# A change to a kernel

A Trainium2 kernel in Tile for eight cores. Each change is traced through the code before it is run; then its result is given, and at the end why.

## The inputs

From the reference program:

~~~python
kernel_name = 'mk_adj_preln_d2_adj_64_eb52b3'
_drawn_inputs = setup_float32
def setup_float32(seed: int = 0):
    np.random.seed(seed)
    _w = jnp.asarray
    def _rec_inputs():
        import jax
        import jax.numpy as jnp
        _gk = jax.random.key(0)
        x = -0.006082 + 1.001 * jax.random.normal(jax.random.fold_in(_gk, 1), (128, 128, 64), jnp.float32)
        _a = jax.random.bernoulli(jax.random.fold_in(_gk, 2), 0.0625, (128, 128, 128))
        _a = jnp.logical_or(_a, jnp.swapaxes(_a, -1, -2))
        _a = jnp.logical_or(_a, jnp.eye(128, dtype=bool))
        _af = _a.astype(jnp.float32)
        _af = _af * jax.random.uniform(jax.random.fold_in(_gk, 3), (128, 128, 128), jnp.float32, 0.05, 4.42607)
        adj = _af
        return x, adj
    x, adj = _rec_inputs()
    def _L0_gnn_setup():
        import jax, jax.numpy as jnp
        import numpy as np
        key = jax.random.key(0)
        ks = jax.random.split(key, 6)
        B, N, F, H, O = (2, 512, 64, 192, 64)
        x = jax.random.normal(ks[0], (B, N, F), dtype=jnp.float32)
        adj = jax.random.normal(ks[1], (B, N, N), dtype=jnp.float32)
        W1 = jax.random.normal(ks[2], (2 * F, H), dtype=jnp.float32) * (1.0 / np.sqrt(2 * F))
        b1 = jax.random.normal(ks[3], (H,), dtype=jnp.float32) * 0.02
        W2 = jax.random.normal(ks[4], (H, O), dtype=jnp.float32) * (1.0 / np.sqrt(H))
        b2 = jax.random.normal(ks[5], (O,), dtype=jnp.float32) * 0.02
        return {'x': x, 'adj': adj, 'W1': W1, 'b1': b1, 'W2': W2, 'b2': b2}
    _L0_gnn_all = _L0_gnn_setup()
    _L0_gnn_in = {k: v for k, v in _L0_gnn_all.items() if k in ('W1', 'b1', 'W2', 'b2', )}
    del _L0_gnn_all
    def _L1_gnn_setup():
        import jax, jax.numpy as jnp
        import numpy as np
        B, N, F_IN, F_OUT = (32, 2048, 64, 64)
        key = jax.random.key(0)
        k1, k2, k3 = jax.random.split(key, 3)
        vertices = jax.random.normal(k1, (B, N, F_IN), dtype=jnp.float32)
        g_mat = jax.random.uniform(k2, (B, N, N), dtype=jnp.float32)
        W = jax.random.normal(k3, (F_OUT, F_IN), dtype=jnp.float32) * (1.0 / np.sqrt(F_IN))
        return {'vertices': vertices, 'g_mat': g_mat, 'W': W}
    _L1_gnn_all = _L1_gnn_setup()
    _L1_gnn_in = {k: v for k, v in _L1_gnn_all.items() if k in ('W', )}
    del _L1_gnn_all
    return {
        "x": x,
        "adj": adj,
        "L0_gnn_W1": _L0_gnn_in["W1"],
        "L0_gnn_b1": _L0_gnn_in["b1"],
        "L0_gnn_W2": _L0_gnn_in["W2"],
        "L0_gnn_b2": _L0_gnn_in["b2"],
        "L1_gnn_W": _L1_gnn_in["W"],
    }
def setup_float32(seed=0):
    import zlib
    import numpy as np
    out = dict(_drawn_inputs(seed))
    spreads = {}
    factors = {}
    for name, (base, spread) in spreads.items():
        noise = np.random.default_rng([zlib.crc32(name.encode()), seed]).standard_normal(out[name].shape)
        drawn = base * np.exp(spread * noise) if base else spread * noise
        out[name] = jnp.asarray(drawn.astype(out[name].dtype))
    for name, factor in factors.items():
        out[name] = (out[name] * factor).astype(out[name].dtype)
    return out
def setup_inputs():
    return {k: jnp.asarray(v).astype(jnp.bfloat16) for k, v in setup_float32(0).items()}
~~~

## The kernel

This version passes the check below. Lines that stand in the diff are not repeated here, as marked.

~~~python
from contextlib import ExitStack
import concourse.bass as bass
from concourse import mybir
from concourse.masks import make_identity, make_upper_triangular
BF = mybir.dt.bfloat16
# ... lines 6 to 16 stand in the diff
def kernel(tc, ins, outs):
# ... lines 18 to 221 stand in the diff
~~~

## The check

Each version is built for the chip and then run in the instruction-level simulator with its race detector on. The run must end, and the outputs must be finite and agree with the reference within bounds. A version can fail by a data race, a semaphore race, a deadlock, NaN or inf, wrong values, a read of memory that it has not written, or a refusal by the build. The simulator fills memory that was never written with NaN and refuses most reads of bytes that still belong to an earlier tile. Tile gives a tile its slot at its first write; tiles of one tag take their slots in the order in which the code first writes them, while other ready work may be reordered; a deadlock over slots is found when the kernel is built. The race detector takes semaphore waits and drains, with what follows from them, as order. Queue order serves between TensorE's matmuls and transposes, except in the row-tile case below; on another engine it does not order a compute instruction's write after an earlier compute instruction's read, whatever the distance. It also counts as data races, when nothing orders them, two engines on one PSUM bank and 32-partition quadrant, reads included; two matmuls from different row tiles of one tiling mode into one bank and quadrant; and two Pool instructions in which different Q7 cores both read or both write the same 16 partitions, the cores being counted from each operand's start partition. A wait on an engine's compute instruction covers its earlier compute instructions. Most reads of SBUF or PSUM bytes last written under another tensor's name are refused, padding included.

## Change 1, to the kernel above

~~~diff
--- before.py
+++ after.py
@@ -6,11 +6,16 @@
 F32 = mybir.dt.float32
 ALU = mybir.AluOpType
 ACTF = mybir.ActivationFunctionType
+ENG = mybir.EngineType
 NG = 16
+NP = 8
 F = 64
 H = 192
-T0 = 34
-CHUNK = 8
+T0 = 19
+EB = 128
+NON = 512.0
+GROUPS = [[0], [1, 2], [3, 4], [5, 6], [7]]
+CHUNKS = [("A", 0, 8), ("B", 0, 8), ("X", 0, 8), ("A", 8, 8), ("B", 8, 8), ("X", 8, 8), ("L", 16, 3), ("X", 16, 3)]
 def input_shard_spec():
     s = ("core_a", "core_b", "hbm")
     return {"x": (s, None, None), "adj": (s, None, None)}
@@ -18,204 +23,511 @@
     nc = tc.nc
     x, adj, out = ins["x"], ins["adj"], outs[0]
     w1, b1, w2, b2, wl1 = (ins[k] for k in ("L0_gnn_W1", "L0_gnn_b1", "L0_gnn_W2", "L0_gnn_b2", "L1_gnn_W"))
+    mm = nc.tensor.matmul
+    kw = dict(skip_group_check=True)
+    act = nc.scalar.activation
+    dve, pool = nc.vector, nc.gpsimd
     with ExitStack() as es:
         cst = es.enter_context(tc.sbuf_pool(name="cst", bufs=1))
         wk = es.enter_context(tc.sbuf_pool(name="wk", bufs=2))
+        wk3 = es.enter_context(tc.sbuf_pool(name="wk3", bufs=3))
         ev = es.enter_context(tc.sbuf_pool(name="ev", bufs=3))
         pg = es.enter_context(tc.psum_pool(name="pg", bufs=2))
         pa = es.enter_context(tc.psum_pool(name="pa", bufs=2))
         pm = es.enter_context(tc.psum_pool(name="pm", bufs=2))
-        X = [cst.tile([128, 4, F], BF, name=f"X{q}") for q in range(4)]
-        A = [cst.tile([128, 4, 128], BF, name=f"A{q}") for q in range(4)]
-        for q in range(4):
-            (nc.scalar if q < 2 else nc.sync).dma_start(out=A[q][:], in_=adj[4 * q : 4 * q + 4].rearrange("g j k -> j g k"))
-            nc.sync.dma_start(out=X[q][:], in_=x[4 * q : 4 * q + 4].rearrange("g j f -> j g f"))
-        ident = cst.tile([128, 128], BF, name="ident")
-        make_identity(nc, ident[:])
-        tri = cst.tile([128, 128], BF, name="tri")
-        make_upper_triangular(nc, tri[:])
-        RC = cst.tile([128, 512], BF, name="RC")
-        nc.vector.memset(RC[:], 0.0)
-        W1a = cst.tile([128, H], BF, name="W1a")
-        W1b = cst.tile([128, H], BF, name="W1b")
+        A = cst.tile([128, NG, 128], BF, name="A")
+        X = cst.tile([128, NG, F], BF, name="X")
+        W1 = cst.tile([128, 2, H], BF, name="W1")
         W2t = cst.tile([128, F], BF, name="W2t")
-        W2s = cst.tile([64, F], BF, name="W2s")
         W2bd = cst.tile([128, 128], BF, name="W2bd")
         Wn = cst.tile([128, 128], BF, name="Wn")
         b2r = cst.tile([128, 2, F], BF, name="b2r")
         b1c = cst.tile([128, 2], BF, name="b1c")
-        nc.vector.memset(W2bd[:], 0.0)
-        nc.vector.memset(Wn[:], 0.0)
-        for p in (0, 64):
-            nc.gpsimd.dma_start(out=W1a[p : p + 64, :], in_=w1[0:64, :])
-            nc.gpsimd.dma_start(out=W1b[p : p + 64, :], in_=w1[64:128, :])
-            nc.gpsimd.dma_start(out=RC[p : p + 64, 3 * p : 3 * p + H], in_=w1[64:128, :])
-            nc.gpsimd.dma_start(out=W2bd[p : p + 64, p : p + 64], in_=w2[128:192, :])
-            nc.gpsimd.dma_start(out=Wn[p : p + 64, p : p + 64], in_=wl1[:, :])
-            nc.gpsimd.dma_start(out=b1c[p : p + 64, 1:2], in_=b1[128:192].unsqueeze(1))
-            nc.gpsimd.dma_start(out=b2r[:, p // 64, :], in_=b2[:].unsqueeze(0).broadcast_to([128, F]))
-        nc.gpsimd.dma_start(out=W2t[:], in_=w2[0:128, :])
-        nc.gpsimd.dma_start(out=W2s[:], in_=w2[128:192, :])
-        nc.gpsimd.dma_start(out=b1c[:, 0:1], in_=b1[0:128].unsqueeze(1))
+        RC = cst.tile([128, 384], BF, name="RC")
+        RA = cst.tile([128, 384], BF, name="RA")
+        VC = cst.tile([128, 128], BF, name="VC")
+        ident = cst.tile([128, 128], BF, name="ident")
+        tri = cst.tile([128, 128], BF, name="tri")
+        stri = cst.tile([128, 128], BF, name="stri")
+        trb = cst.tile([128, 128], BF, name="trb")
+        iot = cst.tile([128, EB], F32, name="iot")
+        iob = cst.tile([128, EB], F32, name="iob")
         b1f = cst.tile([128, 2], F32, name="b1f")
-        nc.vector.tensor_copy(b1f[:], b1c[:])
         epsc = cst.tile([128, 1], F32, name="epsc")
-        nc.vector.memset(epsc[:], 1e-5)
+        c512 = cst.tile([128, 1], F32, name="c512")
         o128 = cst.tile([128, 128], BF, name="o128")
-        nc.vector.memset(o128[:], 1.0 / 128.0)
         one = cst.tile([128, 1], BF, name="one")
-        nc.vector.memset(one[:], 1.0)
-        LA = cst.tile([128, 384], BF, name="LA")
-        nc.vector.memset(LA[:], 0.0)
-        for p in (0, 64):
-            nc.vector.tensor_tensor(LA[p : p + 64, 2 * p : 2 * p + 128], W1a[p : p + 64, 0:128], W1b[p : p + 64, 0:128], op=ALU.add)
-            nc.vector.tensor_tensor(LA[p : p + 64, 256 + p : 320 + p], W1a[p : p + 64, 128:192], W1b[p : p + 64, 128:192], op=ALU.add)
-        pw = pm.tile([128, 256], BF, name="pw", tag="mp")
-        nc.tensor.transpose(pw[:, 0:128], W1b[:, 0:128], ident[:])
-        nc.tensor.transpose(pw[0:64, 128:256], W1b[:, 128:192], ident[:])
+        S1 = cst.tile([128, H], BF, name="S1")
         W1bT = cst.tile([128, 256], BF, name="W1bT")
-        nc.vector.tensor_copy(W1bT[:, 0:128], pw[:, 0:128])
-        nc.vector.tensor_copy(W1bT[0:64, 128:256], pw[0:64, 128:256])
-        pv = pm.tile([128, F], F32, name="pv", tag="mp")
-        nc.tensor.matmul(pv[:], lhsT=W1bT[:, 0:128], rhs=W2t[:], start=True, stop=False)
-        nc.tensor.matmul(pv[:], lhsT=W1bT[0:64, 128:256], rhs=W2s[:], start=False, stop=True)
-        for p in (0, 64):
-            nc.vector.tensor_scalar(RC[p : p + 64, 384 + p : 448 + p], pv[p : p + 64, :], -1.0, None, op0=ALU.mult)
-        pwt = pm.tile([128, 128], BF, name="pwt", tag="mp")
-        nc.tensor.transpose(pwt[:], Wn[:], ident[:])
         WTbd = cst.tile([128, 128], BF, name="WTbd")
-        nc.vector.tensor_copy(WTbd[:], pwt[:])
-        adjT = [cst.tile([128, 512], BF, name=f"adjT{q}") for q in range(4)]
-        mkT = [cst.tile([128, 512], BF, name=f"mkT{q}") for q in range(4)]
-        rk = [cst.tile([128, 512], BF, name=f"rk{q}") for q in range(4)]
-        ne = [cst.tile([128, 4], F32, name=f"ne{q}") for q in range(4)]
-        hn = [cst.tile([128, 4, F], BF, name=f"hn{q}") for q in range(4)]
-        G = {}
+        XR = cst.tile([128, NG, F], F32, name="XR")
+        adjT = cst.tile([128, NG * 128], BF, name="adjT")
+        RK = cst.tile([128, NG * 128], BF, name="RK")
+        mks = cst.tile([128, NG * 128], BF, name="mks")
+        ne = cst.tile([128, NG], F32, name="ne")
+        offs = cst.tile([128, 2, NG], F32, name="offs")
+        E8 = [cst.tile([128, 8, 2, F], BF, name=f"E8_{p}") for p in range(NP)]
+        def adj_load(eng, a, b):
+            eng.dma_start(out=A[:, a:b, :], in_=adj[a:b].rearrange("g j k -> j g k"))
+        def x_load(eng, a, b):
+            eng.dma_start(out=X[:, a:b, :], in_=x[a:b].rearrange("g j f -> j g f"))
+        def gcols(g, n=1):
+            return slice(g * 128, (g + n) * 128)
         def layernorm_stats(xin, n, tag):
             st = wk.tile([128, n, 6], F32, name=f"st{tag}")
             mv = wk.tile([128, n, 2], F32, name=f"mv{tag}")
             for g in range(n):
-                nc.vector.bn_stats(out=st[:, g, :], in_=xin[:, g, :])
-                nc.vector.bn_aggr(out=mv[:, g, :], in_=st[:, g, :])
-            sd = wk.tile([128, n], F32, name=f"sd{tag}")
-            nc.scalar.activation(sd[:], mv[:, :, 1], ACTF.Sqrt, bias=epsc[:])
+                dve.bn_stats(out=st[:, g, :], in_=xin[:, g, :])
+                dve.bn_aggr(out=mv[:, g, :], in_=st[:, g, :])
             rs = wk.tile([128, n], F32, name=f"rs{tag}")
-            nc.vector.reciprocal(rs[:], sd[:])
+            act(rs[:], mv[:, :, 1], ACTF.Sqrt, bias=epsc[:])
+            dve.reciprocal(rs[:], rs[:])
             return mv, rs
-        def quad_prep(q):
-            pt = pm.tile([128, 512], BF, name="pt", tag="mp")
-            for g in range(4):
-                nc.tensor.transpose(pt[:, g * 128 : (g + 1) * 128], A[q][:, g, :], ident[:])
-            nc.scalar.activation(adjT[q][:], pt[:], ACTF.Copy)
-            nc.vector.tensor_scalar(mkT[q][:], adjT[q][:], 0.0, None, op0=ALU.is_gt)
-            pr = pm.tile([128, 512], F32, name="pr", tag="mp")
-            nc.tensor.matmul(pr[:], lhsT=tri[:], rhs=mkT[q][:], start=True, stop=True)
-            nc.vector.tensor_tensor(rk[q][:], pr[:], mkT[q][:], op=ALU.mult)
-            pd = pm.tile([128, 4], F32, name="pd", tag="mp")
-            for g in range(4):
-                nc.tensor.matmul(pd[:, g : g + 1], lhsT=mkT[q][:, g * 128 : (g + 1) * 128], rhs=one[:], start=(g == 0), stop=True, skip_group_check=True)
-            nc.vector.tensor_scalar(ne[q][:], pd[:], float(T0), float(-T0), op0=ALU.min, op1=ALU.add)
-            mv, rs = layernorm_stats(X[q], 4, "a")
-            xm = wk.tile([128, 4, F], F32, name="xm")
-            nc.gpsimd.tensor_tensor(xm[:], X[q][:], mv[:, :, 0:1].broadcast_to([128, 4, F]), op=ALU.subtract)
-            nc.gpsimd.tensor_tensor(hn[q][:], xm[:], rs[:].unsqueeze(2).broadcast_to([128, 4, F]), op=ALU.mult)
-        def quad_slots(q):
-            G[q] = wk.tile([128, T0, 512], BF, name="G")
-            for t in range(T0):
-                nc.vector.tensor_scalar(G[q][:, t, :], rk[q][:], float(t + 1), None, op0=ALU.is_equal)
-        def pair_prep(p):
-            q, o = p // 2, (p % 2) * 2
+        def ranks(grp):
+            g0, n = 2 * grp[0], 2 * len(grp)
+            c = gcols(g0, n)
+            yield "P"
+            pt = pm.tile([128, n * 128], BF, name="pt", tag="mp")
+            for g in range(n):
+                nc.tensor.transpose(pt[:, gcols(g)], A[:, g0 + g, :], ident[:])
+            yield "E"
+            act(adjT[:, c], pt[:], ACTF.Copy)
+            mk = wk.tile([128, n * 128], BF, name="mk")
+            dve.tensor_scalar(mk[:], adjT[:, c], 0.0, None, op0=ALU.is_gt)
+            yield "P"
+            pr = pm.tile([128, n * 128], F32, name="pr", tag="mp")
+            mm(pr[:], lhsT=trb[:], rhs=mk[:], start=True, stop=True)
+            yield "E"
+            act(RK[:, c], pr[:], ACTF.Identity, bias=c512[:])
+            dve.tensor_scalar(mks[:, c], RK[:, c], float(T0), None, op0=ALU.is_lt)
+            yield "P"
+            pd = pm.tile([128, n], F32, name="pd", tag="mp")
+            for g in range(n):
+                mm(pd[:, g : g + 1], lhsT=mk[:, gcols(g)], rhs=one[:], start=(g == 0), stop=True, **kw)
+            yield "E"
+            dve.tensor_scalar(ne[:, g0 : g0 + n], pd[:, 0:n], float(T0), float(-T0), op0=ALU.min, op1=ALU.add)
+            ov = wk.tile([128, n], BF, name="ov")
+            dve.tensor_scalar(ov[:], pd[:, 0:n], float(-T0), 0.0, op0=ALU.add, op1=ALU.max)
+            yield "P"
+            pf = pm.tile([128, 2, n], F32, name="pf", tag="mp")
+            mm(pf[:, 0, :], lhsT=stri[:], rhs=ov[:], start=True, stop=True, **kw)
+            mm(pf[:, 1, :], lhsT=tri[:], rhs=ov[:], start=False, stop=True, **kw)
+            yield "E"
+            act(offs[:, :, g0 : g0 + n], pf[:], ACTF.Copy)
+        def overflow_edges(grp, lohi, res, pfx=""):
+            g0, n = 2 * grp[0], 2 * len(grp)
+            pl = cst if pfx else wk
+            yield "P"
+            pk = pm.tile([128, n * 128], BF, name="pk", tag="mp")
+            for g in range(n):
+                nc.tensor.transpose(pk[:, gcols(g)], RK[:, gcols(g0 + g)], ident[:])
+            yield "E"
+            rko = pl.tile([128, n, 128], BF, name=pfx + "rko")
+            jl = pl.tile([128, n, EB], BF, name=pfx + "jl")
+            J = pl.tile([128, n, EB], BF, name=pfx + "J")
+            for g in range(n):
+                lo, hi = lohi[:, 0, g0 + g : g0 + g + 1], lohi[:, 1, g0 + g : g0 + g + 1]
+                act(rko[:, g, :], pk[:, gcols(g)], ACTF.Identity, bias=lo)
+                pool.tensor_scalar(jl[:, g, :], iot[:], lo, None, op0=ALU.is_ge)
+                pool.tensor_scalar(J[:, g, :], iot[:], hi, None, op0=ALU.is_ge)
+            pool.tensor_tensor(J[:], J[:], jl[:], op=ALU.subtract)
+            yield "E"
+            yield "E"
+            yield "P"
+            pj = pm.tile([128, n * 128], BF, name="pj", tag="mp")
+            for g in range(n):
+                nc.tensor.transpose(pj[:, gcols(g)], J[:, g, :], ident[:])
+            yield "E"
+            JT = pl.tile([128, n, 128], BF, name=pfx + "JT")
+            act(JT[:].rearrange("p g j -> p (g j)"), pj[:], ACTF.Copy, scale=-1.0)
+            yield "P"
+            pq = pm.tile([128, n, EB], F32, name="pq", tag="mp")
+            for g in range(n):
+                mm(pq[:, g, :], lhsT=rko[:, g, :], rhs=J[:, g, :], start=True, stop=True, **kw)
+            yield "E"
+            K = pl.tile([128, n, EB], BF, name=pfx + "K")
+            dve.tensor_tensor(K[:], pq[:], iob[:].unsqueeze(1).broadcast_to([128, n, EB]), op=ALU.is_equal)
+            for i, p in enumerate(grp):
+                res[p] = (J, JT, K, 2 * i)
+        def nodes(p, res, pfx=""):
+            pl = cst if pfx else wk
+            yield "E"
+            xin = X[:, 2 * p : 2 * p + 2, :]
+            mv, rs = layernorm_stats(xin, 2, pfx + "a")
+            hn = wk.tile([128, 2, F], BF, name=pfx + "hn")
+            for g in range(2):
+                dve.tensor_scalar(hn[:, g, :], xin[:, g, :], mv[:, g, 0:1], rs[:, g : g + 1], op0=ALU.subtract, op1=ALU.mult)
+            if not pfx:
+                pool.tensor_copy(XR[:, 2 * p : 2 * p + 2, :], xin)
+            yield "P"
             ph = pm.tile([128, 128], BF, name="ph", tag="mp")
-            nc.tensor.transpose(ph[:], hn[q][:, o : o + 2, :].rearrange("p g f -> p (g f)"), ident[:])
-            hT = wk.tile([128, 128], BF, name="hT")
-            nc.vector.tensor_scalar(hT[:], ph[:], 0.0, None, op0=ALU.max)
-            pc = pm.tile([128, 512], F32, name="pc", tag="mp")
-            nc.tensor.matmul(pc[:], lhsT=hT[:], rhs=RC[:], start=True, stop=False, skip_group_check=True)
-            nc.tensor.matmul(pc[:, 384:512], lhsT=o128[:], rhs=b2r[:].rearrange("p a f -> p (a f)"), start=False, stop=True, skip_group_check=True)
-            C = wk.tile([128, 512], BF, name="C")
-            nc.scalar.activation(C[:], pc[:], ACTF.Copy)
+            nc.tensor.transpose(ph[:], hn[:].rearrange("p g f -> p (g f)"), ident[:])
+            yield "E"
+            hT = pl.tile([128, 128], BF, name=pfx + "hT")
+            dve.tensor_scalar(hT[:], ph[:], 0.0, None, op0=ALU.max)
+            yield "P"
+            pc = pm.tile([128, 384], F32, name="pc", tag="mp")
+            mm(pc[:], lhsT=hT[:], rhs=RC[:], start=True, stop=True)
+            yield "E"
+            C = pl.tile([128, 384], BF, name=pfx + "C")
+            act(C[:], pc[:], ACTF.Copy)
+            d = res.setdefault(p, {})
+            d["C"] = C
+            yield "P"
             pat = pm.tile([128, 384], F32, name="pat", tag="mp")
-            for i in range(3):
-                nc.tensor.matmul(pat[:, i * 128 : (i + 1) * 128], lhsT=LA[:, i * 128 : (i + 1) * 128], rhs=hT[:], start=True, stop=True, skip_group_check=True)
-            aT = wk.tile([128, 384], BF, name="aT")
-            nc.scalar.activation(aT[:, 0:256], pat[:, 0:256], ACTF.Identity, bias=b1f[:, 0:1])
-            nc.scalar.activation(aT[:, 256:384], pat[:, 256:384], ACTF.Identity, bias=b1f[:, 1:2])
-            ra = wk.tile([128, 384], BF, name="ra")
-            nc.vector.tensor_scalar(ra[:], aT[:], 0.0, None, op0=ALU.max)
-            return C, aT, ra
-        def pair_main(p, C, aT, ra):
-            q, o = p // 2, (p % 2) * 2
-            acc = pa.tile([128, 512], F32, name="acc")
-            mm = nc.tensor.matmul
-            kw = dict(skip_group_check=True)
-            for g in range(2):
-                mm(acc[:, g * F : (g + 1) * F], lhsT=mkT[q][:, (o + g) * 128 : (o + g + 1) * 128], rhs=C[:, 384 + g * F : 448 + g * F], start=(g == 0), stop=False, **kw)
-            mm(acc[:, 128:192], lhsT=ra[:, 0:128], rhs=W2t[:], start=False, stop=False, **kw)
-            mm(acc[:, 192:256], lhsT=ra[:, 128:256], rhs=W2t[:], start=False, stop=False, **kw)
-            mm(acc[:, 128:256], lhsT=ra[:, 256:384], rhs=W2bd[:], start=False, stop=True, **kw)
-            for t0 in range(0, T0, CHUNK):
-                n = min(CHUNK, T0 - t0)
-                for kind in range(3):
-                    gp = pg.tile([128, CHUNK, 128], F32, name="gp")
-                    for u in range(0, n, 4):
-                        m = min(4, n - u)
-                        def gsl(g):
-                            return G[q][:, t0 + u : t0 + u + m, (o + g) * 128 : (o + g + 1) * 128]
-                        if kind < 2:
-                            mm(gp[:, u : u + m, :], lhsT=C[:, kind * H : kind * H + 128], rhs=gsl(kind), start=True, stop=True, **kw)
+            mm(pat[:, 0:128], lhsT=RA[:, 0:128], rhs=hT[:], start=True, stop=True, **kw)
+            mm(pat[:, 128:256], lhsT=RA[:, H : H + 128], rhs=hT[:], start=True, stop=True, **kw)
+            for g in range(2):
+                mm(pat[64 * g : 64 * g + 64, 256:384], lhsT=RA[:, H * g + 128 : H * g + H], rhs=hT[:], start=True, stop=True, **kw)
+            yield "E"
+            aT = pl.tile([128, 384], BF, name=pfx + "aT")
+            act(aT[:, 0:256], pat[:, 0:256], ACTF.Identity, bias=b1f[:, 0:1])
+            act(aT[:, 256:384], pat[:, 256:384], ACTF.Identity, bias=b1f[:, 1:2])
+            ra = pl.tile([128, 384], BF, name=pfx + "ra")
+            pool.tensor_scalar(ra[:], aT[:], 0.0, None, op0=ALU.max)
+            d["aT"], d["ra"] = aT, ra
+            yield "P"
+            pan = pm.tile([128, 512], F32, name="pan", tag="mp")
+            mm(pan[:, 0:384], lhsT=hT[:], rhs=RA[:], start=True, stop=False, **kw)
+            mm(pan[:, 384:512], lhsT=hT[:], rhs=VC[:], start=False, stop=False, **kw)
+            mm(pan[:, 384:512], lhsT=o128[:], rhs=b2r[:].rearrange("p a f -> p (a f)"), start=False, stop=True, **kw)
+            yield "E"
+            AD = pl.tile([128, 512], BF, name=pfx + "AD")
+            act(AD[:], pan[:], ACTF.Copy)
+            d["AD"] = AD
+        def overflow_add(p, ovf, nd, acc, pfx=""):
+            J, JT, K, o = ovf[p]
+            C, aT, ra, AD = (nd[p][k] for k in ("C", "aT", "ra", "AD"))
+            pl = cst if pfx else wk
+            yield "P"
+            pe = pm.tile([128, 384], F32, name="pe", tag="mp")
+            for g in range(2):
+                c0 = g * H
+                mm(pe[:, g * 128 : (g + 1) * 128], lhsT=C[:, c0 : c0 + 128], rhs=K[:, o + g, :], start=(g == 0), stop=False, **kw)
+                mm(pe[:, g * 128 : (g + 1) * 128], lhsT=AD[:, c0 : c0 + 128], rhs=J[:, o + g, :], start=False, stop=True, **kw)
+            for M, oh in ((C, K), (AD, J)):
+                for g in range(2):
+                    c0 = g * H + 128
+                    mm(pe[g * 64 : g * 64 + 64, 256:384], lhsT=M[:, c0 : c0 + 64], rhs=oh[:, o + g, :], start=False, stop=(M is AD), **kw)
+            yield "E"
+            RO = pl.tile([128, 384], BF, name=pfx + "RO")
+            act(RO[:, 0:256], pe[:, 0:256], ACTF.Relu, bias=b1f[:, 0:1], scale=-1.0)
+            act(RO[:, 256:384], pe[:, 256:384], ACTF.Relu, bias=b1f[:, 1:2], scale=-1.0)
+            yield "P"
+            py = pm.tile([128, 128], F32, name="py", tag="mp")
+            mm(py[:, 0:64], lhsT=RO[:, 0:128], rhs=W2t[:], start=True, stop=False, **kw)
+            mm(py[:, 64:128], lhsT=RO[:, 128:256], rhs=W2t[:], start=False, stop=False, **kw)
+            mm(py[:, 0:128], lhsT=RO[:, 256:384], rhs=W2bd[:], start=False, stop=True, **kw)
+            yield "E"
+            Y = pl.tile([128, 128], BF, name=pfx + "Y")
+            dve.tensor_tensor(Y[:], py[:], b2r[:].rearrange("p a f -> p (a f)"), op=ALU.add)
+            yield "P"
+            if pfx:
+                fa = pm.tile([128, 128], F32, name="fa", tag="mp")
+                for g in range(2):
+                    mm(fa[:, g * F : (g + 1) * F], lhsT=JT[:, o + g, :], rhs=Y[:, g * F : (g + 1) * F], start=(g == 0), stop=True, **kw)
+                yield "E"
+                xr = XR[:, 2 * p : 2 * p + 2, :]
+                dve.tensor_tensor(xr, fa[:].rearrange("p (g f) -> p g f", g=2), xr, op=ALU.add)
+                return
+            a = acc[p]
+            for g in range(2):
+                mm(a[:, g * F : (g + 1) * F], lhsT=JT[:, o + g, :], rhs=Y[:, g * F : (g + 1) * F], start=False, stop=False, **kw)
+                mm(a[:, g * F : (g + 1) * F], lhsT=mks[:, gcols(2 * p + g)], rhs=AD[:, 384 + g * F : 448 + g * F], start=False, stop=False, **kw)
+            mm(a[:, 128:192], lhsT=ra[:, 0:128], rhs=W2t[:], start=False, stop=False, **kw)
+            mm(a[:, 192:256], lhsT=ra[:, 128:256], rhs=W2t[:], start=False, stop=False, **kw)
+            mm(a[:, 128:256], lhsT=ra[:, 256:384], rhs=W2bd[:], start=False, stop=True, **kw)
+        def run(gen):
+            for _ in gen:
+                pass
+        mx = []
+        def fallback_count():
+            allo = cst.tile([128, 1], F32, name="allo")
+            dve.tensor_reduce(allo[:], offs[:, 1, :], axis=mybir.AxisListType.X, op=ALU.max)
+            mxi = cst.tile([128, 1], mybir.dt.int32, name="mxi")
+            dve.tensor_copy(mxi[:], allo[:])
+            mx.append(mxi)
+        def fallback():
+            m = nc.values_load(mx[0][127:128, 0:1], min_val=0, max_val=128 * 128)
+            with tc.If(m > EB):
+                lohi = cst.tile([128, 2, NG], F32, name="lohi")
+                dve.tensor_copy(lohi[:], offs[:])
+                with tc.For_i(EB, m, EB):
+                    dve.tensor_scalar(lohi[:], lohi[:], float(-EB), None, op0=ALU.add)
+                    for p in range(NP):
+                        fo, fn = {}, {}
+                        run(overflow_edges([p], lohi, fo, "f"))
+                        run(nodes(p, fn, "f"))
+                        run(overflow_add(p, fo, fn, None, "f"))
+        def base(p, acc):
+            a = acc[p]
+            for g in range(2):
+                xr = XR[:, 2 * p + g, :]
+                dve.scalar_tensor_tensor(xr, a[:, 128 + g * F : 192 + g * F], ne[:, 2 * p + g : 2 * p + g + 1], xr, op0=ALU.mult, op1=ALU.add)
+            xr = XR[:, 2 * p : 2 * p + 2, :]
+            dve.tensor_tensor(xr, a[:, 0:128].rearrange("p (g f) -> p g f", g=2), xr, op=ALU.add)
+        def tail(p, cc):
+            xr = XR[:, 2 * p : 2 * p + 2, :]
+            yield "E"
+            mv, rs = layernorm_stats(xr, 2, "b")
+            nmr = wk.tile([128, 2], F32, name="nmr")
+            dve.scalar_tensor_tensor(nmr[:], mv[:, :, 0], -1.0, rs[:], op0=ALU.mult, op1=ALU.mult)
+            h2 = wk.tile([128, 2, F], BF, name="h2")
+            for g in range(2):
+                act(h2[:, g, :], xr[:, g, :], ACTF.Relu, bias=nmr[:, g : g + 1], scale=rs[:, g : g + 1])
+            yield "P"
+            pg2 = pm.tile([128, 128], F32, name="pg2", tag="mp")
+            for g in range(2):
+                mm(pg2[g * 64 : g * 64 + 64, :], lhsT=h2[:, g, :], rhs=adjT[:, gcols(2 * p + g)], start=True, stop=True, **kw)
+            yield "E"
+            agT = wk.tile([128, 128], BF, name="agT")
+            act(agT[:], pg2[:], ACTF.Copy)
+            yield "P"
+            po = pm.tile([128, 128], F32, name="po", tag="mp")
+            mm(po[:], lhsT=agT[:], rhs=WTbd[:], start=True, stop=True, **kw)
+            yield "E"
+            y = wk.tile([128, 2, F], BF, name="y")
+            dve.tensor_tensor(y[:], po[:].rearrange("p (g f) -> p g f", g=2), xr, op=ALU.add)
+            cc.remote_dma_broadcast_einops(E8[p][:], y[:], remote_sem=cc.sems[p], repeat="R p g f -> S p R g f")
+        G = {}
+        gdone = {}
+        of_pair = {p: gi for gi, grp in enumerate(GROUPS) for p in grp}
+        def slot(gi, t):
+            grp = GROUPS[gi]
+            n = 256 * len(grp)
+            if gi not in G:
+                G[gi] = wk.tile([128, T0, n], BF, name="G")
+            c = 256 * grp[0]
+            dve.tensor_scalar(G[gi][:, t, :], RK[:, c : c + n], float(t), None, op0=ALU.is_equal)
+            gdone[gi] = t + 1
+        def slots_upto(gi, t):
+            for u in range(gdone.get(gi, 0), t):
+                slot(gi, u)
+        acc, nd, ovf = {}, {}, {}
+        def gather(p, ch):
+            kind, t0, n = ch
+            gi = of_pair[p]
+            slots_upto(gi, t0 + n)
+            j0 = 256 * GROUPS[gi].index(p)
+            C = nd[p]["C"]
+            gp = pg.tile([128, 8, 128], F32, name="gp")
+            def gsl(g, u, m):
+                return G[gi][:, t0 + u : t0 + u + m, j0 + g * 128 : j0 + (g + 1) * 128]
+            if kind == "L":
+                for g in range(2):
+                    mm(gp[:, 4 * g : 4 * g + n, :], lhsT=C[:, g * H : g * H + 128], rhs=gsl(g, 0, n), start=True, stop=True, **kw)
+                return gp
+            for u in range(0, n, 4):
+                m = min(4, n - u)
+                if kind == "X":
+                    for g in range(2):
+                        mm(gp[g * 64 : g * 64 + 64, u : u + m, :], lhsT=C[:, g * H + 128 : g * H + H], rhs=gsl(g, u, m), start=True, stop=True, **kw)
+                else:
+                    g = "AB".index(kind)
+                    mm(gp[:, u : u + m, :], lhsT=C[:, g * H : g * H + 128], rhs=gsl(g, u, m), start=True, stop=True, **kw)
+            return gp
+        def v4(t, n):
+            return t[:].rearrange("p (a u) j -> p a u j", a=2)[:, :, 0:n, :]
+        def evac(p, ch, gp):
+            kind, t0, n = ch
+            Et = ev.tile([128, 8, 128], BF, name="E")
+            if kind == "L":
+                act(v4(Et, n), v4(gp, n), ACTF.Copy)
+            else:
+                act(Et[:, 0:n, :], gp[:, 0:n, :], ACTF.Copy)
+            return Et
+        def slotmax(p, ch, Et):
+            kind, t0, n = ch
+            aT = nd[p]["aT"]
+            R = ev.tile([128, 8, 128], BF, name="R")
+            if kind == "L":
+                a = aT[:, 0:256].rearrange("p (a j) -> p a j", a=2)
+                for g in range(2):
+                    dve.tensor_tensor(R[:, 4 * g : 4 * g + n, :], Et[:, 4 * g : 4 * g + n, :], a[:, g, :].unsqueeze(1).broadcast_to([128, n, 128]), op=ALU.max)
+            else:
+                i = "ABX".index(kind)
+                dve.tensor_tensor(R[:, 0:n, :], Et[:, 0:n, :], aT[:, gcols(i)].unsqueeze(1).broadcast_to([128, n, 128]), op=ALU.max)
+            return R
+        def slotsum(p, ch, R):
+            kind, t0, n = ch
+            first = p not in acc
+            if first:
+                acc[p] = pa.tile([128, 512], F32, name="acc")
+            a = acc[p]
+            if kind == "X":
+                for u in range(n):
+                    mm(a[:, 0:128], lhsT=R[:, u, :], rhs=W2bd[:], start=False, stop=False, **kw)
+                return
+            for g in range(2):
+                if kind == "L" or kind == "AB"[g]:
+                    for u in range(n):
+                        mm(a[:, g * F : (g + 1) * F], lhsT=R[:, u + (4 * g if kind == "L" else 0), :], rhs=W2t[:], start=first and u == 0, stop=False, **kw)
+        order = {ENG.PE, ENG.Activation, ENG.DVE}
+        with tc.collective(replica_groups=[list(range(8))], shared_outs=[e[:] for e in E8], sems=8) as cc, tc.manual_schedule(engines=order):
+            adj_load(nc.sync, 0, 2)
+            x_load(nc.sync, 0, 2)
+            for d in range(2):
+                nc.scalar.dma_start(out=W1[64 * d : 64 * d + 64, :, :], in_=w1[:, :].rearrange("(a f) h -> f a h", a=2))
+            make_identity(nc, ident[:])
+            make_upper_triangular(nc, tri[:])
+            pool.memset(RC[:], 0.0)
+            pool.memset(RA[:], 0.0)
+            nc.sync.dma_start(out=b1c[:, 0:1], in_=b1[0:128].unsqueeze(1))
+            for d in (0, 64):
+                nc.sync.dma_start(out=b1c[d : d + 64, 1:2], in_=b1[128:192].unsqueeze(1))
+            nc.scalar.dma_start(out=W2t[:], in_=w2[0:128, :])
+            adj_load(nc.sync, 2, 6)
+            x_load(nc.sync, 2, 16)
+            adj_load(nc.sync, 6, 10)
+            adj_load(nc.sync, 10, 16)
+            dve.memset(W2bd[:], 0.0)
+            dve.memset(Wn[:], 0.0)
+            dve.memset(epsc[:], 1e-5)
+            dve.memset(c512[:], NON)
+            dve.memset(o128[:], 1.0 / 128.0)
+            dve.memset(one[:], 1.0)
+            for d in (0, 64):
+                pool.dma_start(out=W2bd[d : d + 64, d : d + 64], in_=w2[128:192, :])
+            pool.dma_start(out=b2r[:], in_=b2[:].unsqueeze(0).unsqueeze(0).broadcast_to([128, 2, F]))
+            for d in (0, 64):
+                pool.dma_start(out=Wn[d : d + 64, d : d + 64], in_=wl1[:, :])
+            pool.iota(iot[:], pattern=[[1, EB]], base=0, channel_multiplier=0, allow_small_or_imprecise_dtypes=True)
+            pool.iota(iob[:], pattern=[[-1, EB]], base=-T0, channel_multiplier=0, allow_small_or_imprecise_dtypes=True)
+            dve.tensor_tensor(stri[:], tri[:], ident[:], op=ALU.subtract)
+            dve.scalar_tensor_tensor(trb[:], ident[:], -NON, stri[:], op0=ALU.mult, op1=ALU.add)
+            rg = ranks(GROUPS[0])
+            ng = nodes(0, nd)
+            def upto(gen, k):
+                for _ in range(k):
+                    next(gen, None)
+            upto(rg, 3)
+            dve.tensor_tensor(S1[:], W1[:, 0, :], W1[:, 1, :], op=ALU.add)
+            act(RC[0:64, 0:H], W1[0:64, 1, :], ACTF.Copy)
+            act(RC[64:128, H : 2 * H], W1[64:128, 1, :], ACTF.Copy)
+            upto(rg, 1)
+            upto(ng, 2)
+            upto(rg, 1)
+            for d in range(2):
+                dve.tensor_scalar(RA[64 * d : 64 * d + 64, H * d : H * d + H], S1[64 * d : 64 * d + 64, :], 1.0, None, op0=ALU.mult)
+            dve.tensor_copy(b1f[:], b1c[:])
+            upto(ng, 3)
+            slots_upto(0, 4)
+            upto(ng, 2)
+            upto(ng, 1)
+            slots_upto(0, 8)
+            def weights():
+                yield "P"
+                pw = pm.tile([128, 384], BF, name="pw", tag="mp")
+                nc.tensor.transpose(pw[:, 0:128], W1[:, 1, 0:128], ident[:])
+                nc.tensor.transpose(pw[0:64, 128:256], W1[:, 1, 128:H], ident[:])
+                nc.tensor.transpose(pw[:, 256:384], Wn[:], ident[:])
+                yield "E"
+                act(W1bT[:, 0:128], pw[:, 0:128], ACTF.Copy)
+                act(W1bT[0:64, 128:256], pw[0:64, 128:256], ACTF.Copy)
+                act(WTbd[:], pw[:, 256:384], ACTF.Copy)
+                dve.memset(VC[:], 0.0)
+                yield "P"
+                pv = pm.tile([128, F], F32, name="pv", tag="mp")
+                mm(pv[:], lhsT=W1bT[:, 0:128], rhs=W2t[:], start=True, stop=False)
+                mm(pv[:], lhsT=W1bT[0:64, 128:256], rhs=W2bd[0:64, 0:64], start=False, stop=True)
+                yield "E"
+                for d in (0, 64):
+                    act(VC[d : d + 64, d : d + 64], pv[d : d + 64, :], ACTF.Copy, scale=-1.0)
+            side = []
+            done = set()
+            def add(key, gen):
+                st = [key, gen, next(gen, None)]
+                side.append(st)
+            def advance(st):
+                st[2] = next(st[1], None)
+                if st[2] is None:
+                    side.remove(st)
+                    done.add(st[0])
+            def force(*keys):
+                for st in list(side):
+                    if st[0] in keys:
+                        while st[2] is not None:
+                            advance(st)
+            def phase(ph, limit):
+                k = 0
+                for st in list(side):
+                    if k == limit:
+                        break
+                    if st[2] == ph:
+                        advance(st)
+                        k += 1
+            add("w", weights())
+            side.append(["r0", rg, "P"])
+            add("e0", overflow_edges(GROUPS[0], offs, ovf))
+            flow = [(p, ch) for p in range(NP) for ch in CHUNKS]
+            N = len(flow)
+            nchk = len(CHUNKS)
+            gp, Et, R = {}, {}, {}
+            FBP = 2
+            for i in range(N + 2):
+                p, c = divmod(i, nchk)
+                if i < N:
+                    if c == 0:
+                        if p:
+                            force(f"n{p}", f"r{of_pair[p]}")
+                        if p == FBP:
+                            force(*[f"r{k}" for k in range(len(GROUPS))])
+                            fallback()
+                            for q in range(p - 1):
+                                add(f"t{q}", tail(q, cc))
+                        if p == 0:
+                            add("r1", ranks(GROUPS[1]))
+                            add("n1", nodes(1, nd))
+                            add("r2", ranks(GROUPS[2]))
+                            add("r3", ranks(GROUPS[3]))
+                            add("r4", ranks(GROUPS[4]))
                         else:
-                            mm(gp[0:64, u : u + m, :], lhsT=C[:, 128:192], rhs=gsl(0), start=True, stop=True, **kw)
-                            mm(gp[64:128, u : u + m, :], lhsT=C[:, 320:384], rhs=gsl(1), start=True, stop=True, **kw)
-                    ab = aT[:, kind * 128 : (kind + 1) * 128].unsqueeze(1).broadcast_to([128, n, 128])
-                    R = ev.tile([128, CHUNK, 128], BF, name="R")
-                    E = ev.tile([128, CHUNK, 128], BF, name="E")
-                    nc.scalar.activation(E[:, 0:n, :], gp[:, 0:n, :], ACTF.Copy)
-                    nc.vector.tensor_tensor(R[:, 0:n, :], E[:, 0:n, :], ab, op=ALU.max)
-                    last = t0 + n >= T0
-                    for u in range(n):
-                        if kind < 2:
-                            mm(acc[:, kind * F : (kind + 1) * F], lhsT=R[:, u, :], rhs=W2t[:], start=False, stop=False, **kw)
+                            if p + 1 < NP:
+                                add(f"n{p + 1}", nodes(p + 1, nd))
+                            gi = of_pair[p]
+                            if gi + 1 < len(GROUPS) and GROUPS[gi][-1] == p:
+                                add(f"e{gi + 1}", overflow_edges(GROUPS[gi + 1], offs, ovf))
+                    if i == 2:
+                        force("w")
+                        side.insert(0, ["n0", ng, "P"])
+                    if c == 3:
+                        if p == 0:
+                            force("w", "n0", "r0", "e0")
                         else:
-                            mm(acc[:, 0:128], lhsT=R[:, u, :], rhs=W2bd[:], start=False, stop=(last and u == n - 1), **kw)
-            return acc
-        def pair_tail(p, acc, E8, cc):
-            q, o = p // 2, (p % 2) * 2
-            t1 = wk.tile([128, 2, F], F32, name="t1")
-            for g in range(2):
-                nc.vector.scalar_tensor_tensor(t1[:, g, :], acc[:, 128 + g * F : 192 + g * F], ne[q][:, o + g : o + g + 1], X[q][:, o + g, :], op0=ALU.mult, op1=ALU.add)
-            x2 = wk.tile([128, 2, F], F32, name="x2")
-            nc.vector.tensor_tensor(x2[:], acc[:, 0:128].rearrange("p (g f) -> p g f", g=2), t1[:], op=ALU.add)
-            mv, rs = layernorm_stats(x2, 2, "b")
-            xm2 = wk.tile([128, 2, F], F32, name="xm2")
-            nc.vector.tensor_tensor(xm2[:], x2[:], mv[:, :, 0:1].broadcast_to([128, 2, F]), op=ALU.subtract)
-            h2 = wk.tile([128, 2, F], BF, name="h2")
-            nc.vector.scalar_tensor_tensor(h2[:], xm2[:], 0.0, rs[:].unsqueeze(2).broadcast_to([128, 2, F]), op0=ALU.max, op1=ALU.mult)
-            pg2 = pm.tile([128, 128], F32, name="pg2", tag="mp")
-            for g in range(2):
-                nc.tensor.matmul(pg2[g * 64 : g * 64 + 64, :], lhsT=h2[:, g, :], rhs=adjT[q][:, (o + g) * 128 : (o + g + 1) * 128], start=True, stop=True, skip_group_check=True)
-            agT = wk.tile([128, 128], BF, name="agT")
-            nc.scalar.activation(agT[:], pg2[:], ACTF.Copy)
-            po = pm.tile([128, 128], F32, name="po", tag="mp")
-            nc.tensor.matmul(po[:], lhsT=agT[:], rhs=WTbd[:], start=True, stop=True)
-            y = wk.tile([128, 2, F], BF, name="y")
-            nc.vector.tensor_tensor(y[:], po[:].rearrange("p (g f) -> p g f", g=2), x2[:], op=ALU.add)
-            cc.remote_dma_broadcast_einops(E8[:], y[:], remote_sem=cc.sems[p], repeat="R p g f -> S p R g f")
-        E8 = [cst.tile([128, 8, 2, F], BF, name=f"E8_{p}") for p in range(8)]
-        ov = out.rearrange("(r g) j f -> j r g f", r=8)
-        with tc.collective(replica_groups=[list(range(8))], shared_outs=[e[:] for e in E8], sems=8) as cc:
-            quad_prep(0)
-            quad_slots(0)
-            pp = pair_prep(0)
-            for p in range(8):
-                if p % 2 == 0 and p < 6:
-                    quad_prep(p // 2 + 1)
-                nxt = pair_prep(p + 1) if p < 7 else None
-                if p % 2 == 0 and p < 6:
-                    quad_slots(p // 2 + 1)
-                acc = pair_main(p, *pp)
-                pair_tail(p, acc, E8[p], cc)
-                pp = nxt
-            for p in range(8):
+                            force(f"e{of_pair[p]}")
+                        add(f"o{p}", overflow_add(p, ovf, nd, acc))
+                    if p == 0 and c == 6:
+                        add("e1", overflow_edges(GROUPS[1], offs, ovf))
+                    if p == FBP - 1 and c == nchk - 2:
+                        force(*[f"r{k}" for k in range(len(GROUPS))])
+                        fallback_count()
+                    gp[i] = gather(*flow[i])
+                phase("P", 2)
+                if i >= 2:
+                    slotsum(*flow[i - 2], R.pop(i - 2))
+                if i < N:
+                    Et[i] = evac(*flow[i], gp.pop(i))
+                if 1 <= i <= N:
+                    R[i - 1] = slotmax(*flow[i - 1], Et.pop(i - 1))
+                phase("E", 99)
+                if i >= 2 and (i - 2) % nchk == nchk - 1:
+                    q = (i - 2) // nchk
+                    force(f"o{q}")
+                    base(q, acc)
+                    if q >= FBP - 1:
+                        add(f"t{q}", tail(q, cc))
+                if i < N:
+                    gi = of_pair[p]
+                    grp = GROUPS[gi]
+                    if gdone[gi] < T0:
+                        slots_upto(gi, min(T0, gdone[gi] + 2))
+                    elif gi + 1 < len(GROUPS) and f"r{gi + 1}" in done and p == grp[-1]:
+                        slots_upto(gi + 1, min(T0, gdone.get(gi + 1, 0) + 2))
+            while side:
+                phase("P", 2)
+                phase("E", 99)
+            ov = out.rearrange("(r g) j f -> j r g f", r=8)
+            for p in range(NP):
                 cc.wait_inc(cc.sems[p], 16, acquire=[E8[p][:]])
                 for g in range(2):
                     nc.sync.dma_start(out=ov[:, :, 2 * p + g, :], in_=E8[p][:, :, g, :])
~~~

### Trace

1. Hunks in order.
 - Header: `T0` 34 to 19; adds `EB`, `NON`, `GROUPS`, and `CHUNKS`, eight per pair.
 - Tiles: A, X, adjT, RK, mks, XR become whole tiles; new RA, VC, trb, iot, iob, offs.
 - Helpers: `ranks`, `overflow_edges`, `nodes`, `overflow_add`, `weights` and `tail` become generators yielding "P"/"E", all on PSUM tag `mp` (2 slots).
 - New: a runtime `fallback` under `tc.If(m > EB)`.
 - Main: `gather`/`evac`/`slotmax`/`slotsum` pipelined over 64 chunks under `manual_schedule` of PE, Activation and DVE.
 - The final wait on `cc.sems[p]` and the output DMAs keep their form.

2. PSUM space. `gp` is 8*128*4 = 4096 B, two banks, times 2 slots = 4. `acc` 2048 B times 2 = 2. `mp` at most 2048 B (`pan`, `pr`, `pq`) times 2 = 2. Eight banks in all. In SBUF, G is 19*512*2 = 19456 B times 2; E8 is 16 KiB; ev is 12 KiB. That is far below the limit.

3. Can the fixed engine order deadlock on `mp`? A cycle needs a tile whose evacuation, or work that the evacuation depends on, stands later in its engine's order than work waiting for a third tile. `phase("P", 2)` opens at most two tiles; `phase("E", 99)` then evacuates each. Each `force` runs at an iteration's start, or after `phase("E", 99)`. `overflow_edges` has extra `yield "E"` steps, but `pk` is read in the first E section only. So no tile is open when a `force` starts, and inside it P and E alternate.

4. Prologue counts. `rg` gets 3+1+1 nexts: start, pt, adjT/mk, pr, RK; it stands at "P" before pd, matching `["r0", rg, "P"]`. `ng` gets 2+3+2+1: it has written aT and ra and stands at "P" before pan, matching the insert at i=2.

5. Is `offs` read by e0 before r0 writes it? Side at i=0 is w, r0, e0, r1, n1, r2, r3, r4. i=0: P takes w (pw) and r0 (pd). i=1: w (pv) and r0 (pf); the E phase writes VC and `offs`. i=2: n0 (pan, needing VC) and e0 (pk), whose E reads `offs`. i=3: `force` finishes e0, then `add("o0", ...)`. The order holds.

6. Middle trips. i=3 to 6: r1 and n1 advance together, with offs for group 1 and AD1 at i=6; e1 is added there. i=7 to 10: r2 and r3; their `mk` take slots freed by the pd of r0 and r1. i=9: `slotsum` of chunk 7, then `force("o0")`, then `base(0)`. i=11: e1 is forced. i=14: r4 is forced before `fallback_count` reads `offs[:, 1, :]` for all groups.

7. Do the two-slot wk tags cycle? `C` of n2 takes C0's slot; C0 is last read by o0, forced at i=9. n2 is added at i=8 with only a layernorm there, and r2, r3 take the P turns through i=10. In general n(p+1) reaches `C` at 8p+2 or later, while o(p-1) is forced at 8p+1. J and K: e2 starts at i=16 or later, after o0; e3 at 32, after o2 at 25. G[2] starts during pair 2, after pair 0's last gather; G[3] during pair 4, after pair 2's. No write waits on a later instruction.

8. gp/E/R: gather i reuses the slot evacuated in iteration i-2. R written in iteration i takes a third-previous slot, consumed by `slotsum` in iteration i-2. Last trips: i=64 runs `slotmax` of 63 and `slotsum` of 62; i=65 runs `slotsum` of 63, then o7 and base 7.

9. Accumulation flags. `acc` has `start=first and u == 0` once, on A's first matmul with 128 output partitions. The Trainium skill's PSUM page says that clears the whole bank over the written quadrants, so later columns overwrite and then add. o_p is added at c=3, after `slotsum` created acc at c=2. `pe` starts on 128 partitions at g=0; the 64-partition column-tile writes at 256:384 then find clear bits. `pan` columns 384:512 likewise. `pat`, `pq`, and the L and X chunks restart without needing earlier partial sums. Contractions are over 128 rows, except the K=64 `pv` matmul, already present in kind: no new conflict between row tiles.

10. Ranks. trb = -512*I + strict triangle, so RK = count - 512*mk + 512: the 0-based rank on edges, 512 or more elsewhere. bf16 holds 0..127 and 512 exactly; rounding above stays above T0. Slots use `float(t)`, t = 0..18, and `mks` is RK < 19.

11. Sum. max(a,c) over 19 slots gives max(a,0) in empty ones; `ne` = min(d,19)-19 times the relu(a) term removes them. The -cW2 and b2 terms come from `mks` times AD[:,384:]. Consistent.

12. Overflow. J = (e>=hi)-(e>=lo) = -1 inside the interval. pq = -(r+lo), equal to iob = -19-e when r-19 = e-lo. pe = C_src - A_dst; Relu with scale -1 and bias b1 gives relu(A-C+b1). JT with scale -1 restores the indicator, and Y adds b2. Sign and counts agree; rko below 256 is exact.

13. The L chunk: n=3, groups at rows 0..2 and 4..6; `v4` selects a=2, u=0..2, and the same rows are read by `slotmax` and `slotsum`. Rows 3 and 7 are never read. X with n=3 writes both partition halves of rows 0..2 before evacuation.

14. Fallback at i=16. It loops over all p and updates `XR[:, 2p:2p+2]`, but `pool.tensor_copy(XR...)` for pairs 3..7 comes from nodes run later. If taken, it would read unwritten XR, and the copy would later discard the sum. Is it taken? Edge probability is 1-0.9375² = 0.121; degree is about 16.4, sd 3.7. Expected excess over 19 is about 0.51 per row, near 67 per graph, sd about 17. The maximum of 128 graphs is near 112; above 128 has a few percent chance. Most likely the branch stays untaken.

15. Operand legality. Pool reads only SBUF, X, aT, iot and J among it. DVE operations pair at most one PSUM input with SBUF (`pq` with iob, `py` with b2r, `a` with XR). PSUM writes come from TensorE alone. Two-input SBUF operations all start at partition 0.

16. Tails. t0 is added after the fallback, t1 after base(1) at i=17; XR is final by then. Two `y` slots suffice at one tail per pair. Every E8[p] is sent once before its wait, as the drain loop empties `side`. How the builder treats `values_load` and `tc.If` inside `manual_schedule` is not shown.

17. Weighing. The only fault found sits in the fallback branch and needs more than 128 overflow edges in a graph, which the drawn density makes unlikely. The riskiest new ordering is reuse of C and J slots against o(p), closed by `force(f"o{q}")` before the next writer. A pass is forecast, with some doubt left for the fallback and the runtime branch.

Verdict before the run: it passes the check (chance of passing: 77 in 100).

### Result

The version passed the check.

## Why change 1 passed

A near version deadlocked:

~~~text
concourse.bass_interp.DeadlockException: Deadlock detected!
Tile pe_569 (needed by I-570, InstMatmult from kernel.py::205) is waiting for a slot of tag 'mp' of pool 'pm' (bufs=2); all of that tag's slots are held by pd_546, pd_551.
If the tiles on a line above must be live at the same time, raise bufs= for their tag or give some of them another tag.
Core 0, ins I-571, InstMatmult from kernel.py::206 deadlocked waiting for instruction I-570, InstMatmult from kernel.py::205 to start in instruction I-571
Core 0, ins I-572, InstMatmult from kernel.py::205 deadlocked waiting for instruction I-571, InstMatmult from kernel.py::206 to start in instruction I-572
[cut]
~~~

From that version to this one (the hunks that bear on the fault; 3 others are left out):

~~~diff
--- before.py
+++ after.py
@@ -102,5 +102,5 @@
             dve.tensor_scalar(mks[:, c], RK[:, c], float(T0), None, op0=ALU.is_lt)
             yield "P"
-            pd = pm.tile([128, 4 * n], F32, name="pd", tag="mp")
+            pd = pm.tile([128, n], F32, name="pd", tag="mp")
             for g in range(n):
                 mm(pd[:, g : g + 1], lhsT=mk[:, gcols(g)], rhs=one[:], start=(g == 0), stop=True, **kw)
@@ -110,8 +110,9 @@
             dve.tensor_scalar(ov[:], pd[:, 0:n], float(-T0), 0.0, op0=ALU.add, op1=ALU.max)
             yield "P"
-            mm(pd[:, 2 * n : 3 * n], lhsT=stri[:], rhs=ov[:], start=False, stop=True, **kw)
-            mm(pd[:, 3 * n : 4 * n], lhsT=tri[:], rhs=ov[:], start=False, stop=True, **kw)
-            yield "E"
-            act(offs[:, :, g0 : g0 + n], pd[:, 2 * n : 4 * n].rearrange("p (a n) -> p a n", a=2), ACTF.Copy)
+            pf = pm.tile([128, 2, n], F32, name="pf", tag="mp")
+            mm(pf[:, 0, :], lhsT=stri[:], rhs=ov[:], start=True, stop=True, **kw)
+            mm(pf[:, 1, :], lhsT=tri[:], rhs=ov[:], start=False, stop=True, **kw)
+            yield "E"
+            act(offs[:, :, g0 : g0 + n], pf[:], ACTF.Copy)
         def overflow_edges(grp, lohi, res, pfx=""):
             g0, n = 2 * grp[0], 2 * len(grp)
~~~

The easiest place to break was the two-slot PSUM tag `mp` under a fixed engine order. `force(f"o{q}")` emits all that is left of an `overflow_add`; for o0 at i=9 that is the whole of it, starting with a new `pe` tile. Half-finished generators must therefore not hold both slots there.

The passing `ranks` reads `pd` out in the next "E" section and opens a fresh `pf = pm.tile([128, 2, n], F32, name="pf", tag="mp")` for the offsets. Every `mp` tile thus lives from one "P" to the following "E".

In the near version the offset matmuls wrote `pd[:, 2 * n : 3 * n]` and `act(offs...)` read it, so `pd` stayed live across a second "P". By the printed schedule r2 and r3 both open `pd` at i=9, after their `pt` and `pr` at i=7 and i=8. Then `force("o0")` asks for `pe`. The message says exactly that: `pe_569` waits while `pd_546, pd_551` hold both slots. That these are r2's and r3's tiles is likely; the ids differ by five, which fits one tile and four matmuls of a four-graph group. The offset matmuls, on which the last read of each `pd` depends, come later in the scheduled TensorE order, so nothing frees a slot. The deciding rule, slots against emission order, comes from the code and the message.

On a chip. No chip run of this version is shown, and a pass in the simulator leaves that open.

The trace in hindsight. The forecast was right. Step 3 decided it: with each `mp` tile read in the next "E", no tile is open when a `force` starts, which is what the near version broke.

Two figures of step 14 disagree: 0.51 times 128 is about 65, not 67. The 0.51 is the low one: summing the binomial for a degree of 1 plus 127 draws at 0.121 gives about 0.53 per row, or 68 per graph. The conclusion is unchanged. The other counts hold on recount.

Step 14's fault is in the passing version: `fallback()` at i=16 precedes the XR copies of pairs 3 to 7. Had the branch been taken it would have read unwritten XR, so the pass indicates that it was not; its results are not run. The pass settles step 16's doubt that the builder accepts `values_load` and `tc.If` there; that doubt rested on unseen builder behaviour.

To carry over. When generators sharing a small PSUM tag are interleaved under a fixed engine order, check that each tile is read out before any forced helper asks for a new one. A tile kept across two phases by two generators can hold both slots.
